# A change to a kernel

A Trainium2 kernel in raw Bass. Each change is traced through the code before it is run; then its result is given, and at the end why.

## The inputs

From the reference program:

~~~python
kernel_name = 'mk_vit_tower_postln_d1_tok_img1024_r4_bcb6dd'
~~~

The reference program's inputs, by name, type and shape:

~~~text
x: float32 [16, 3, 96, 96]
L0_tok_W: float32 [256, 768]
L0_tok_b: float32 [256]
L0_tok_cls_token: float32 [1, 1, 256]
L0_tok_pos_embedding: float32 [1, 37, 256]
L0_attn_ln1_g: float32 [256]
L0_attn_ln1_b: float32 [256]
L0_attn_ln2_g: float32 [256]
L0_attn_ln2_b: float32 [256]
L0_attn_q_U: float32 [256, 16, 48]
L0_attn_q_V: float32 [16, 48, 16]
L0_attn_q_b: float32 [16, 16]
L0_attn_k_U: float32 [256, 16, 48]
L0_attn_k_V: float32 [16, 48, 16]
L0_attn_k_b: float32 [16, 16]
L0_attn_v_U: float32 [256, 16, 48]
L0_attn_v_V: float32 [16, 48, 16]
L0_attn_v_b: float32 [16, 16]
L0_attn_out_U: float32 [256, 192]
L0_attn_out_V: float32 [192, 256]
L0_attn_out_b: float32 [256]
L0_attn_fc1_U: float32 [256, 128]
L0_attn_fc1_V: float32 [128, 1024]
L0_attn_fc1_b: float32 [1024]
L0_attn_fc2_U: float32 [1024, 128]
L0_attn_fc2_V: float32 [128, 256]
L0_attn_fc2_b: float32 [256]
L0_ffn_gate_w: float32 [15, 256]
L0_ffn_fc1_w: float32 [15, 512, 256]
L0_ffn_fc1_b: float32 [15, 512]
L0_ffn_geglu_mult: float32 [15, 256]
L0_ffn_fc2_w: float32 [15, 256, 256]
L0_ffn_fc2_b: float32 [15, 256]
L0_ffn_s_fc1_w: float32 [1024, 256]
L0_ffn_s_fc1_b: float32 [1024]
L0_ffn_s_geglu_mult: float32 [512]
L0_ffn_s_fc2_w: float32 [256, 512]
L0_ffn_s_fc2_b: float32 [256]
~~~

## The kernel

This version passes the check below. Parts that the changes do not touch are left out, as marked.

~~~python
from contextlib import ExitStack
import numpy as np
import concourse.bass as bass
from concourse import mybir
F32 = mybir.dt.float32
F32R = mybir.dt.float32r
BF16 = mybir.dt.bfloat16
ACT = mybir.ActivationFunctionType
ALU = mybir.AluOpType
AX = mybir.AxisListType
P = 128
B, CH, IMG, PATCH = 16, 3, 96, 16
NPATCH = (IMG // PATCH) ** 2
S = NPATCH + 1
T = B * S
NH = 2
HB = B // NH
HT = T // NH
HP = HB * NPATCH
D = 256
DC = D // P
KP = CH * PATCH * PATCH // P
H, DH, R = 16, 16, 48
HC = P // DH
R_OUT, RO = 192, 96
R_MLP = 128
FI = 4 * D
FIC = FI // P
E, TOPK, F, FS = 15, 3, 256, 512
NS = FS // F
NE = NS + E
# ... lines 32 to 34 left out
G3 = 3
NG = (H + G3 - 1) // G3
PAIRS = B // 2
QB = 64
QROWS = QB + S
# ... lines 40 to 47 stand in the diff
def _col(n):
    global _v
    _v += n
    return _v - n
C_TOKB, C_POS, C_CLS = _col(DC), _col(DC * S), _col(DC)
C_LN1G, C_LN1B, C_LN2G, C_LN2B = _col(DC), _col(DC), _col(DC), _col(DC)
C_QB, C_KB, C_VB, C_OUTB = _col(DC), _col(DC), _col(DC), _col(DC)
# ... lines 55 to 61 stand in the diff
    ctx = ExitStack()
    with ctx:
        def sb(name, shape, dt=F32):
            return ctx.enter_context(nc.sbuf_tensor(name, shape, dt))
        def sem(name):
            return ctx.enter_context(nc.semaphore(name))
# ... lines 68 to 71 left out
        vec = sb("vec_sb", [P, NVEC])
        cst = sb("cst_sb", [P, NCST])
        ident, ones_d = cst[:, C_ID:C_ID + P], cst[:, C_ONES:C_ONES + P]
# ... lines 75 to 78 left out
        h0 = sb("h0", [P, DC, T])
# ... lines 80 to 82 left out
        kT = sb("kT", [P, DC, T])
        h3 = sb("h3", [P, DC, T])
# ... lines 85 to 88 left out
        ou_sb = sb("ou_sb", [RO, 2, D])
        ov_sb = sb("ov_sb", [RO, 2, D])
# ... lines 91 to 98 stand in the diff
        dsc, prob = (soft_mem[:, i * 2 * H * S:(i + 1) * 2 * H * S].rearrange("p (a h s) -> p a h s", a=2, h=H)
# ... lines 100 to 108 left out
        f1v = sb("f1v", [P, FI])
        f2u = sb("f2u", [P, FIC, R_MLP])
        f2v = sb("f2v", [P, D])
# ... lines 112 to 133 left out
        at = 2 * 2 * DC * HC * S
        kblk = ut_mem[:, 0:at].rearrange("p (a u c h s) -> p a u c h s", a=2, u=2, c=DC, h=HC)
        cT, h1, hs = (ut_mem[:, at + i * DC * T:at + (i + 1) * DC * T].rearrange("p (c t) -> p c t", c=DC)
                      for i in range(3))
        hm = pt_mem[:, 0:FIC * HT].rearrange("p (f t) -> p f t", f=FIC)
        gel = pt_mem[:, FIC * HT:(FIC + 2) * HT].rearrange("p (j t) -> p j t", j=2)
        z1 = tw_mem[:, 0:T].rearrange("p (n t) -> p n t", n=NH)
        z2 = tw_mem[:, T:2 * T].rearrange("p (n t) -> p n t", n=NH)
        ps = ctx.enter_context(nc.psum_tensor("ps", [P, 8, 512], F32))
        ld_patch = [sem(f"ld_patch{k}") for k in range(KP)]
        ld_cst, ld_vec, ld_out = sem("ld_cst"), sem("ld_vec"), sem("ld_out_w")
        ld_qkv = [sem(f"ld_qkv{i}") for i in range(3)]
        ld_mlp, ld_gate, ld_b2 = sem("ld_mlp"), sem("ld_gate"), sem("ld_b2")
        ld_exp = [sem("ld_exp0"), sem("ld_exp1")]
# ... lines 148 to 158 stand in the diff
        op_mm, op_done = sem("op_mm"), sem("op_done")
        sum_done = sem("sum_done")
        z1_mm, z1_done, hm_mm, hm_done = sem("z1_mm"), sem("z1_done"), sem("hm_mm"), sem("hm_done")
        z2_mm, z2_done, mo_mm, mo_done = sem("z2_mm"), sem("z2_done"), sem("mo_mm"), sem("mo_done")
        lg_mm, gt, top_done = sem("lg_mm"), sem("gate_chain"), sem("top_done")
        gt_exp = sem("gate_exp")
        xs_hi, xs_lo = sem("xs_hi"), sem("xs_lo")
        w1_hi_done, w2_hi_done, w1_lo_done, w2_lo_done = sem("w1_hi"), sem("w2_hi"), sem("w1_lo"), sem("w2_lo")
        small_done = sem("small_done")
        g_mm, x_mm, gel_done, t1_done, t2_done = sem("g_mm"), sem("x_mm"), sem("gel_done"), sem("t1_done"), sem("t2_done")
# ... lines 169 to 180 stand in the diff
            return nc.tensor.matmul(o, w, x, start=start, stop=stop)
        def weight3(w, o, w_h, w_l, x_h, x_l, first, last):
            mm(o, w(w_h), x_h, start=first, stop=False)
# ... lines 184 to 196 stand in the diff
        def over_experts(fori, expert):
            expert(0, 0, 0)
# ... lines 199 to 207 left out
        def _(sp):
# ... lines 209 to 218 left out
            sp.dma_start(f1u[:, :], fc1_u).then_inc(ld_mlp, 16)
            sp.dma_start(f1v[:, :], fc1_v).then_inc(ld_mlp, 16)
            sp.dma_start(f2u[:, :], fc2_u).then_inc(ld_mlp, 16)
            sp.dma_start(f2v[:, :], fc2_v).then_inc(ld_mlp, 16)
            sp.dma_start(gw[:, :], gate).then_inc(ld_gate, 16)
            sp.dma_start(b2_sb[:, :], b2).then_inc(ld_b2, 16)
            def expert(e, par, turn):
                if not (isinstance(e, int) and e < 2):
                    sp.wait_ge(small_done, e - 1)
                sp.dma_start(stage[:, par], experts[bass.ds(e * P, P), :]).then_inc(ld_exp[par], 16)
                if isinstance(e, int) and e == 1:
                    sp.wait_ge(gt, GATE_STEPS)
                    for q in range(4):
                        rows = comb_dram.rearrange("e (t q c) -> e t q c", q=4, c=32)[:, :, q, :]
                        sp.dma_start(rows, combT[32 * q:32 * q + NE, :, :]).then_inc(st_comb, 16)
                    sp.wait_ge(st_comb, 64)
                    sp.dma_start(comb17[:, :], comb_dram[:, 0:T]).then_inc(ld_c17, 16)
                if not (isinstance(e, int) and e < 2):
                    sp.wait_ge(t2_done, 4 * (e - 1))
                    sp.dma_start(cb[:, par], comb_dram[bass.ds(e, 1), 0:T].to_broadcast([P, T])) \
# ... lines 239 to 246 stand in the diff
        def _(pool):
# ... lines 248 to 261 stand in the diff
                if not (isinstance(p, int) and p < 2):
# ... lines 263 to 274 left out
            stage_values(0, 0)
# ... lines 276 to 283 stand in the diff
            for n in range(NH):
                pool.wait_ge(op_done, DC * (n + 1))
                pool.tensor_tensor(half(hs, n), half(h0, n), half(h1, n), ALU.add).then_inc(sum_done, 1)
# ... lines 287 to 300 left out
        def _(act):
            def squares(ln, n):
                act.wait_ge(ln.cen, n + 1)
# ... lines 304 to 321 stand in the diff
            def w1_hi(e, par, turn):
                act.wait_ge(ld_exp[par], 16 * (turn + 1))
                if not (isinstance(e, int) and e < 2):
                    act.wait_ge(x_mm, 4 * (e - 1))
                nc.scalar.activation(w_hi[:, par, 0:W1C], stage[:, par, 0:W1C], ACT.Copy).then_inc(w1_hi_done, 1)
            def w2_hi(e, par, turn):
                if not (isinstance(e, int) and e < 2):
                    act.wait_ge(y_mm, 4 * (e - 1))
                nc.scalar.activation(w_hi[:, par, W1C:W1C + W2C], stage[:, par, W1C:W1C + W2C],
                                     ACT.Copy).then_inc(w2_hi_done, 1)
# ... lines 332 to 344 stand in the diff
                for i, (dst, bias, done) in ((0, (qT, C_QB, q_done)), (2, (vT, C_VB, vt_done))):
# ... lines 346 to 350 left out
            def stage_queries(p, par):
                if not (isinstance(p, int) and p < 2):
                    act.wait_ge(s_mm, p - 1)
                nc.scalar.activation(qst[:, par], qT[:, :, bass.ds(p * (2 * S), 2 * S)], ACT.Copy) \
                    .then_inc(q_staged, 1)
            def exps(p, par):
                act.wait_ge(s_cen, p + 1)
                if not (isinstance(p, int) and p < 2):
                    act.wait_ge(tr_mm, p - 1)
                    act.wait_ge(s_sum, p - 1)
                nc.scalar.activation(prob[0:QROWS, par], dsc[0:QROWS, par], ACT.Exp,
                                     scale=DH ** -0.5).then_inc(s_exp, 1)
            def context_out(p):
                act.wait_ge(ct_mm, p + 1)
                nc.scalar.activation(
                    cT[:, :, bass.ds(p * (2 * S), 2 * S)].rearrange("p c (u s) -> p c u s", u=2),
                    ps[:, 7, 256:256 + DC * P].rearrange("p (c u s) -> p c u s", c=DC, u=2)[:, :, :, 0:S],
                    ACT.Copy).then_inc(ct_done, 1)
            act.wait_ge(q_done, 4)
# ... lines 370 to 379 stand in the diff
                    nc.scalar.activation(pT[:, k * G3:(k + 1) * G3].rearrange("p g q -> p (g q)"),
                                         ps[0:G3 * S, 4 + k, 0:G3 * QROWS], ACT.Copy).then_inc(tr_done, 1)
                act.wait_ge(v_mm, p + 1)
# ... lines 383 to 414 stand in the diff
                    act.wait_ge(y_mm, k - 3)
                nc.scalar.activation(a_hi[:, u], t2[:, u % 2], ACT.Copy).then_inc(ah_done, 1)
            def expert(e, par, turn):
                for u in range(4):
                    k = e * 4 + u
                    j = u % 2
                    act.wait_ge(g_mm, k + 1)
                    if not (isinstance(k, int) and k < 2):
                        act.wait_ge(t1_done, k - 1)
                    if u == 0:
# ... lines 425 to 435 stand in the diff
                    if u == 2 and more:
                        w2_hi(e + 1, 1 - par, turn + par)
# ... lines 438 to 446 stand in the diff
            nc.vector.memset(lg[:, :, :], -1.0).then_inc(init_done, 1)
            dve.wait_ge(ld_cst, 16)
            nc.vector.tensor_copy(ident_bf[:, :], cst[:, C_ID:C_ID + S]).then_inc(init_done, 1)
# ... lines 450 to 456 left out
            for n in range(NH):
                for c in range(DC):
                    dve.wait_ge(emb_mm, 2 * n + c + 1)
                    hv = h0[:, c, :].rearrange("p (b s) -> p b s", b=B)
                    nc.vector.scalar_tensor_tensor(
# ... lines 462 to 465 left out
                        ALU.add, ALU.add).then_inc(emb_done, 1)
            def centre(ln, n, src):
# ... lines 468 to 489 stand in the diff
                    dve.wait_ge(pr_mm, g + 1)
                    nc.vector.tensor_scalar(kT[:, c, n * HT:(n + 1) * HT], ps[:, proj_bank(g), 0:HT],
# ... lines 492 to 498 left out
            def centred(p, par):
                if not (isinstance(p, int) and p < 2):
                    dve.wait_ge(s_exp, p - 1)
                dve.wait_ge(s_max, p + 1)
                nc.vector.tensor_tensor(
                    dsc[0:QROWS, par].rearrange("p (c h) s -> p c h s", c=DC), by_head(par),
                    mx[0:QROWS, par].rearrange("p (c h) -> p c h", c=DC).unsqueeze(3)
                    .to_broadcast([QROWS, DC, HC, S]), ALU.subtract).then_inc(s_cen, 1)
            def sums(p, par):
                dve.wait_ge(s_exp, p + 1)
# ... lines 509 to 610 stand in the diff
                                        ALU.subtract).then_inc(al_done, 1)
            def expert(e, par, turn):
                for u in range(4):
# ... lines 614 to 631 left out
                    if not (isinstance(k, int) and k < 2):
                        dve.wait_ge(al_done, k - 1)
# ... lines 634 to 641 stand in the diff
                dve.wait_ge(y_mm, 4 * (NE - 1) + 2 * n + 2)
                for c in range(DC):
                    nc.vector.tensor_tensor(hs[:, c, n * HT:(n + 1) * HT], ps[:, 2 * n + c, 0:HT],
# ... lines 645 to 668 stand in the diff
                for c in range(DC):
                    for j in range(4):
                        last = mm(ps[32 * j:32 * (j + 1), i, c * D:(c + 1) * D],
                                  vb_sb[:, i, 4 * c + j], ut_sb[:, i, 4 * c + j])
                last.then_inc(cmp_mm, 1)
            def weight_transposed(i):
                pe.wait_ge(wt_out, i + 1)
                for k in range(DC):
                    for c in range(DC):
# ... lines 678 to 683 stand in the diff
                    for c in range(DC):
                        last = mm(ps[:, 2 * n + c, 0:HP], tw_sb[:, k, c * P:(c + 1) * P],
# ... lines 686 to 693 left out
            var(ln1, 0)
# ... lines 695 to 712 stand in the diff
                            pe.wait_ge(q_done, 2)
                            pe.wait_ge(k_done, 2)
                        for k in range(DC):
                            last = mm(ps[:, proj_bank(g), 0:HT], wqkv[:, i, k, c * P:(c + 1) * P],
# ... lines 717 to 723 stand in the diff
# ... lines 724 to 741 left out
# ... lines 742 to 748 stand in the diff
                    hh = min(G3, H - g * G3)
                    at = PSLOT[g] % G3 * QROWS
# ... lines 751 to 757 left out
                for u in range(2):
                    for c in range(DC):
                        last = nc.tensor.transpose(
                            ps[0:G3 * S, 6, u * D + c * P:u * D + (c + 1) * P],
                            vst[:, par, c, u], ident)
# ... lines 763 to 770 stand in the diff
                for u in range(2):
                    for g in range(NG):
                        hh = min(G3, H - g * G3)
                        last = mm(ps[QB * u:QB * u + S, 7, g * G3 * DH:(g * G3 + hh) * DH],
# ... lines 775 to 817 stand in the diff
# ... lines 818 to 832 left out
            def expert(e, par, turn):
                for u in range(4):
                    k = e * 4 + u
                    n, j = u // 2, u % 2
                    if u == 0:
                        pe.wait_ge(w1_lo_done, e + 1)
# ... lines 839 to 844 stand in the diff
                        pe.wait_ge(t1_done, k - 1)
                    for which, done in ((1, g_mm), (0, x_mm)):
                        for c in range(DC):
                            at = c * 2 * F + which * F + j * P
                            last = weight3(lambda w: w[:, par, at:at + P],
                                           ps[:, 4 + 2 * j + (1 - which), 0:HT], w_hi, w_lo,
# ... lines 851 to 857 stand in the diff
                    if u >= 2:
                        down(k - 2, u - 2, par, first=isinstance(e, int) and e == 0 and u == 2,
                             last_one=isinstance(e, int) and e == NE - 1 and u == 3)
                    elif not (isinstance(e, int) and e == 0):
                        down(k - 2, u + 2, 1 - par, first=isinstance(e, int) and e == 1 and u == 0)
# ... lines 863 to 869 left out
            over_experts(pe.Fori, expert)
# ... lines 871 to 879 stand in the diff
    a = a.reshape((a.shape[0] // P, P) + a.shape[1:])
    return np.ascontiguousarray(np.moveaxis(a, 0, 1))
def kernel(**inputs):
# ... lines 883 to 896 left out
# ... lines 897 to 903 stand in the diff
# ... lines 904 to 925 left out
    mult = np.concatenate([a["ffn_s_geglu_mult"].reshape(NS, F), a["ffn_geglu_mult"]])
# ... lines 927 to 939 left out
    comb_dram = nc.dram_tensor("comb_dram", (NE, TPAD), F32, kind="Internal").ap()
# ... lines 941 to 943 left out
~~~

## The check

Each version is built for the chip and then run in the instruction-level simulator with its race detector on. The run must end, and the outputs must be finite and agree with the reference within bounds. A version can fail by a data race, a semaphore race, a deadlock, NaN or inf, wrong values, a read of memory that it has not written, or a refusal by the build. The simulator fills memory that was never written with NaN and refuses most reads of bytes that still belong to an earlier tile. The race detector takes semaphore waits and drains, with what follows from them, as order. Queue order serves between TensorE's matmuls and transposes, except in the row-tile case below; on another engine it does not order a compute instruction's write after an earlier compute instruction's read, whatever the distance. It also counts as data races, when nothing orders them, two engines on one PSUM bank and 32-partition quadrant, reads included; two matmuls from different row tiles of one tiling mode into one bank and quadrant; and two Pool instructions in which different Q7 cores both read or both write the same 16 partitions, the cores being counted from each operand's start partition. A wait on an engine's compute instruction covers its earlier compute instructions. Most reads of SBUF or PSUM bytes last written under another tensor's name are refused, padding included.

## Change 1, to the kernel above

~~~diff
--- before.py
+++ after.py
@@ -40,8 +40,13 @@
 PSLOT = (0, 1, 2, 4, 5, 3)
 TT = 5
 LAST = T - (TT - 1) * P
+SQ = 32
+NQ = P // SQ
+QT = HT // NQ
 TPAD = TT * P
 EPS = 1e-5
+OP_BANK = (0, 4)
+HM_BANK, Z2_BANK, MO_BANK = 6, 4, 2
 GATE_STEPS = 9
 LOG_COLS = 20
 _v = 0
@@ -55,7 +60,7 @@
 C_FC1B, C_FC2B = _col(FIC), _col(DC)
 NVEC = _v
 _v = 0
-C_ID, C_ONES, C_BLK, C_GRP, C_CAUS = _col(P), _col(P), _col(HC), _col(DC * G3), _col(HC * S)
+C_ID, C_ONES, C_SEL, C_BLK, C_GRP, C_CAUS = _col(P), _col(P), _col(P), _col(HC), _col(DC * G3), _col(HC * S)
 NCST = _v
 def vit_tower_kernel(nc, patches, tok_w, vecs, csts, ut, vblk, out_u, out_v, fc1_u, fc1_v, fc2_u, fc2_v,
                      gate, experts, b2, out, comb_dram):
@@ -91,8 +96,9 @@
         wo = sb("wo", [P, DC, D])
         xc = sb("ln_xc", [P, NH, DC, HT])
         sq = sb("ln_sq", [P, NH, DC, HT])
-        sd = sb("ln_sd", [P, NH, HT])
-        rs = sb("ln_rs", [P, NH, HT])
+        sd = sb("ln_sd", [P, NH, QT])
+        rs = sb("ln_rs", [P, NH, QT])
+        fill = sb("fill", [P, HT], BF16)
         qst = sb("qst", [P, 2, DC, 2 * S])
         vst = sb("vst", [P, 2, DC, 2, G3 * S])
         soft_mem = sb("soft_mem", [P, 4 * H * S])
@@ -148,11 +154,12 @@
         ld_cb = [sem("ld_cb0"), sem("ld_cb1")]
         ld_c17 = sem("ld_c17")
         st_comb, st_out = sem("st_comb"), sem("st_out")
+        fill_done = sem("fill_done")
         init_done, warmed = sem("init_done"), sem("warmed")
         emb_mm, emb_done = sem("emb_mm"), sem("emb_done")
         cmp_mm, wt_out, wt_mm, cmp_done = sem("cmp_mm"), sem("wt_out"), sem("wt_mm"), sem("cmp_done")
         pr_mm, q_done, k_done, vt_done = sem("proj_mm"), sem("q_done"), sem("k_done"), sem("vt_done")
-        staged, q_staged, v_staged = sem("staged"), sem("q_staged"), sem("v_staged")
+        staged, k11_staged, q_staged, v_staged = sem("staged"), sem("k11_staged"), sem("q_staged"), sem("v_staged")
         s_mm, s_max, s_cen, s_exp, s_sum, s_rec = (sem(n) for n in ("s_mm", "s_max", "s_cen", "s_exp", "s_sum", "s_rec"))
         v_mm, v_done, tr_mm, tr_done = sem("v_mm"), sem("v_done"), sem("tr_mm"), sem("tr_done")
         pv_mm, cx_done, ct_mm, ct_done = sem("pv_mm"), sem("cx_done"), sem("ct_mm"), sem("ct_done")
@@ -169,12 +176,13 @@
         ah_done, al_done, y_mm = sem("ah_done"), sem("al_done"), sem("y_mm")
         y_done = sem("y_done")
         class Norm:
-            def __init__(self, name, mean_bank, var_bank):
-                self.mean_bank, self.var_bank = mean_bank, var_bank
+            def __init__(self, name, *banks):
+                self.banks = banks
                 self.mean, self.cen, self.sq = sem(name + "_mean"), sem(name + "_cen"), sem(name + "_sq")
                 self.var, self.sd, self.rs = sem(name + "_var"), sem(name + "_sd"), sem(name + "_rs")
-                self.out, self.aff = sem(name + "_out"), sem(name + "_aff")
-        ln1, ln2, ln3, ln4 = Norm("ln1", 4, 6), Norm("ln2", 4, 6), Norm("ln3", 0, 4), Norm("ln4", 4, 6)
+                self.bc, self.out, self.aff = sem(name + "_bc"), sem(name + "_out"), sem(name + "_aff")
+        ln1, ln2, ln3, ln4 = Norm("ln1", 6, 7), Norm("ln2", 2, 3), Norm("ln3", 0, 1), Norm("ln4", 4, 5)
+        VAR = 384
         def half(t, n):
             return t[:, :, n * HT:(n + 1) * HT]
         def mm(o, w, x, start=True, stop=True):
@@ -184,13 +192,18 @@
             mm(o, w(w_h), x_l, start=False, stop=False)
             return mm(o, w(w_l), x_h, start=False, stop=last)
         def over_pairs(fori, turn):
-            turn(0, 0, True)
+            turn(0, 0, 3)
             with fori(0, 2) as i:
-                turn(i * 2 + 1, 1, True)
-                turn(i * 2 + 2, 0, True)
-            turn(5, 1, True)
-            turn(6, 0, False)
-            turn(7, 1, False)
+                turn(i * 2 + 1, 1, 3)
+                turn(i * 2 + 2, 0, 3)
+            turn(5, 1, 2)
+            turn(6, 0, 1)
+            turn(7, 1, 0)
+        def keys_block(eng, p, par, u, c):
+            return eng.tensor_tensor(
+                kblk[:, par, u, c],
+                kT[:, c, bass.ds(p * (2 * S) + u * S, S)].unsqueeze(1).to_broadcast([P, HC, S]),
+                cst[:, C_BLK:C_BLK + HC].unsqueeze(2).to_broadcast([P, HC, S]), ALU.mult)
         def after(eng, semaphore, count):
             if not (isinstance(count, int) and count == 0):
                 eng.wait_ge(semaphore, count)
@@ -239,8 +252,8 @@
                         .then_inc(ld_cb[par], 16)
             over_experts(sp.Fori, expert)
             for n in range(NH):
-                sp.wait_ge(ln4.out, n + 1)
-                for c in range(DC):
+                for c in range(DC):
+                    sp.wait_ge(ln4.out, DC * n + c + 1)
                     sp.dma_start(out[c * P:(c + 1) * P, n * HT:(n + 1) * HT], sq[:, n, c]).then_inc(st_out, 16)
             sp.wait_ge(st_out, 16 * NH * DC)
         @block.gpsimd
@@ -248,14 +261,8 @@
             def stage_keys(p, par):
                 if not (isinstance(p, int) and p < 2):
                     pool.wait_ge(s_mm, p - 1)
-                t0 = p * (2 * S)
-                for u in range(2):
-                    for c in range(DC):
-                        pool.tensor_tensor(
-                            kblk[:, par, u, c],
-                            kT[:, c, bass.ds(t0 + u * S, S)].unsqueeze(1).to_broadcast([P, HC, S]),
-                            cst[:, C_BLK:C_BLK + HC].unsqueeze(2).to_broadcast([P, HC, S]),
-                            ALU.mult).then_inc(staged, 1)
+                for u, c in ((0, 0), (0, 1), (1, 0)):
+                    keys_block(nc.gpsimd, p, par, u, c).then_inc(staged, 1)
             def stage_values(p, par):
                 if isinstance(p, int):
                     pool.wait_ge(vt_done, 2 if p < PAIRS // 2 else 4)
@@ -276,8 +283,8 @@
             stage_values(1, 1)
             pool.wait_ge(k_done, 4)
             pool.wait_ge(vt_done, 4)
-            def turn(p, par, more):
-                if more:
+            def turn(p, par, ahead):
+                if ahead >= 2:
                     stage_keys(p + 2, par)
                     stage_values(p + 2, par)
             over_pairs(pool.Fori, turn)
@@ -304,18 +311,13 @@
                 nc.scalar.activation(sq[:, n], xc[:, n], ACT.Square).then_inc(ln.sq, 1)
             def std(ln, n):
                 act.wait_ge(ln.var, n + 1)
-                nc.scalar.activation(sd[:, n], ps[:, ln.var_bank + n, 0:HT], ACT.Sqrt,
+                nc.scalar.activation(sd[:, n], ps[:, ln.banks[n], VAR:VAR + QT], ACT.Sqrt,
                                      bias=eps_t[:, 0:1]).then_inc(ln.sd, 1)
             def warm(function):
                 nc.scalar.activation(warm_t[:, 0:1], eps_t[:, 0:1], function).then_inc(warmed, 1)
-            def norm_act(ln):
-                squares(ln, 0)
-                squares(ln, 1)
-                std(ln, 0)
-                std(ln, 1)
             def affine_act(ln, n, gamma, beta):
-                act.wait_ge(ln.out, n + 1)
-                for c in range(DC):
+                for c in range(DC):
+                    act.wait_ge(ln.out, DC * n + c + 1)
                     nc.scalar.activation(xn[:, c, n * HT:(n + 1) * HT], sq[:, n, c], ACT.Identity,
                                          bias=vec[:, beta + c:beta + c + 1],
                                          scale=vec[:, gamma + c:gamma + c + 1]).then_inc(ln.aff, 1)
@@ -332,13 +334,16 @@
             act.wait_ge(ld_vec, 16)
             act.wait_ge(init_done, 2)
             warm(ACT.Sqrt)
-            norm_act(ln1)
-            affine_act(ln1, 0, C_LN1G, C_LN1B)
-            affine_act(ln1, 1, C_LN1G, C_LN1B)
+            squares(ln1, 0)
+            squares(ln1, 1)
+            std(ln1, 0)
+            std(ln1, 1)
             for i in range(3):
                 act.wait_ge(wt_mm, i + 1)
                 nc.scalar.activation(wqkv[:, i].rearrange("p c d -> p (c d)"), ps[:, i, :], ACT.Copy) \
                     .then_inc(cmp_done, 1)
+            affine_act(ln1, 0, C_LN1G, C_LN1B)
+            affine_act(ln1, 1, C_LN1G, C_LN1B)
             act.wait_ge(cmp_mm, 4)
             nc.scalar.activation(wo[:, :].rearrange("p c d -> p (c d)"), ps[:, 3, :], ACT.Copy).then_inc(cmp_done, 1)
             for n in range(NH):
@@ -370,10 +375,8 @@
             stage_queries(0, 0)
             stage_queries(1, 1)
             exps(0, 0)
-            exps(1, 1)
-            def turn(p, par, more):
-                if more:
-                    stage_queries(p + 2, par)
+            stage_queries(2, 0)
+            def turn(p, par, ahead):
                 act.wait_ge(tr_mm, p + 1)
                 after(act, pv_mm, p)
                 for k in range(2):
@@ -383,32 +386,45 @@
                 after(act, pv_mm, p)
                 nc.scalar.activation(v3[:, :].rearrange("p u d -> p (u d)"), ps[0:G3 * S, 6, :], ACT.Copy) \
                     .then_inc(v_done, 1)
+                if ahead >= 1:
+                    exps(p + 1, 1 - par)
+                if ahead >= 3:
+                    stage_queries(p + 3, 1 - par)
                 if not (isinstance(p, int) and p == 0):
                     context_out(p - 1)
-                if more:
-                    exps(p + 2, par)
             over_pairs(act.Fori, turn)
+            warm(ACT.Sqrt)
+            squares(ln2, 0)
             context_out(PAIRS - 1)
+            std(ln2, 0)
+            affine_act(ln2, 0, C_LN2G, C_LN2B)
+            for e in range(2):
+                w1_hi(e, e, 0)
+                w2_hi(e, e, 0)
+                if e == 0:
+                    squares(ln2, 1)
+            std(ln2, 1)
+            def mlp_gelu(g):
+                f = g % FIC
+                act.wait_ge(hm_mm, g + 1)
+                nc.scalar.activation(hm[:, f], ps[:, HM_BANK + g % 2, 0:HT], ACT.Gelu_apprx_tanh,
+                                     bias=vec[:, C_FC1B + f:C_FC1B + f + 1]).then_inc(hm_done, 1)
+            for g in range(NH * FIC):
+                mlp_gelu(g)
+                if g == 1:
+                    affine_act(ln2, 1, C_LN2G, C_LN2B)
+                if g == 13:
+                    squares(ln3, 0)
             warm(ACT.Sqrt)
-            norm_act(ln2)
-            affine_act(ln2, 0, C_LN2G, C_LN2B)
-            affine_act(ln2, 1, C_LN2G, C_LN2B)
-            for n in range(NH):
-                for f in range(FIC):
-                    act.wait_ge(hm_mm, FIC * n + f + 1)
-                    if n == 1 and f == 0:
-                        act.wait_ge(z2_mm, 1)
-                    nc.scalar.activation(hm[:, f], ps[:, 2 + f % 2, 0:HT], ACT.Gelu_apprx_tanh,
-                                         bias=vec[:, C_FC1B + f:C_FC1B + f + 1]).then_inc(hm_done, 1)
-                if n == 0:
-                    for e in range(2):
-                        w1_hi(e, e, 0)
-                        w2_hi(e, e, 0)
-            warm(ACT.Sqrt)
-            norm_act(ln3)
-            for n in range(NH):
+            std(ln3, 0)
+            def input_hi(n):
                 act.wait_ge(ln3.aff, n + 1)
                 nc.scalar.activation(half(x_hi, n), half(h3, n), ACT.Copy).then_inc(xs_hi, 1)
+            input_hi(0)
+            squares(ln3, 1)
+            std(ln3, 1)
+            warm(ACT.Gelu)
+            input_hi(1)
             def act_hi(k, u):
                 act.wait_ge(t2_done, k + 1)
                 if not (isinstance(k, int) and k < 4):
@@ -425,11 +441,12 @@
                         act.wait_ge(small_done, e + 1)
                     nc.scalar.activation(gel[:, u % 2], ps[:, 4 + 2 * (u % 2), 0:HT], ACT.Gelu,
                                          bias=small[:, par, j:j + 1]).then_inc(gel_done, 1)
-                    if isinstance(k, int) and k == 0:
+                    if not (isinstance(k, int) and k == 0):
+                        act_hi(k - 1, (u - 1) % 4)
+                    if isinstance(k, int) and k == 3:
                         act.wait_ge(gt, 2)
                         nc.scalar.activation(lg[:, :, 0:E], lg[:, :, 0:E], ACT.Exp).then_inc(gt_exp, 1)
-                    else:
-                        act_hi(k - 1, (u - 1) % 4)
+                        warm(ACT.Gelu)
                     more = not (isinstance(e, int) and (e == 0 or e == NE - 1))
                     if u == 0 and more:
                         w1_hi(e + 1, 1 - par, turn + par)
@@ -438,9 +455,13 @@
             over_experts(act.Fori, expert)
             act_hi(4 * NE - 1, 3)
             warm(ACT.Sqrt)
-            norm_act(ln4)
+            squares(ln4, 0)
+            std(ln4, 0)
+            squares(ln4, 1)
+            std(ln4, 1)
         @block.vector
         def _(dve):
+            nc.vector.memset(fill[:, :], 0.0).then_inc(fill_done, 1)
             nc.vector.memset(eps_t[:, :], EPS).then_inc(init_done, 1)
             nc.vector.memset(ones_t[:, :], 1.0).then_inc(init_done, 1)
             nc.vector.memset(comb[:, :, :], 1.0).then_inc(init_done, 1)
@@ -468,22 +489,25 @@
                 dve.wait_ge(ln.mean, n + 1)
                 nc.vector.tensor_tensor(
                     xc[:, n], half(src, n),
-                    ps[:, ln.mean_bank + n, 0:HT].unsqueeze(1).to_broadcast([P, DC, HT]),
+                    ps[:, ln.banks[n], 0:HT].unsqueeze(1).to_broadcast([P, DC, HT]),
                     ALU.subtract).then_inc(ln.cen, 1)
-            def scale(ln, n, dst):
+            def inverse_std(ln, n):
                 dve.wait_ge(ln.sd, n + 1)
                 nc.vector.reciprocal(rs[:, n], sd[:, n]).then_inc(ln.rs, 1)
-                dve.wait_ge(ln.rs, n + 1)
-                dve.wait_ge(ln.var, n + 1)
-                nc.vector.tensor_tensor(dst, xc[:, n], rs[:, n].unsqueeze(1).to_broadcast([P, DC, HT]),
-                                        ALU.mult).then_inc(ln.out, 1)
+            def scale(ln, n):
+                dve.wait_ge(ln.bc, n + 1)
+                for c in range(DC):
+                    nc.vector.tensor_tensor(sq[:, n, c], xc[:, n, c], ps[:, ln.banks[n], 0:HT],
+                                            ALU.mult).then_inc(ln.out, 1)
             centre(ln1, 0, h0)
             centre(ln1, 1, h0)
             for i in range(3):
                 dve.wait_ge(cmp_mm, i + 1)
                 nc.vector.tensor_copy(wT[:, i].rearrange("p c d -> p (c d)"), ps[:, i, :]).then_inc(wt_out, 1)
-            scale(ln1, 0, sq[:, 0])
-            scale(ln1, 1, sq[:, 1])
+            inverse_std(ln1, 0)
+            inverse_std(ln1, 1)
+            scale(ln1, 0)
+            scale(ln1, 1)
             for n in range(NH):
                 for c in range(DC):
                     g = 6 * n + 2 + c
@@ -509,102 +533,128 @@
                 nc.vector.tensor_reduce(sm[0:QROWS, par], prob[0:QROWS, par], AX.X, ALU.add).then_inc(s_sum, 1)
                 dve.wait_ge(s_sum, p + 1)
                 nc.vector.reciprocal(rsm[0:QROWS, par], sm[0:QROWS, par]).then_inc(s_rec, 1)
+            def key_block(p, par):
+                if not (isinstance(p, int) and p < 2):
+                    dve.wait_ge(s_mm, p - 1)
+                keys_block(nc.vector, p, par, 1, 1).then_inc(k11_staged, 1)
+            dve.wait_ge(k_done, 4)
+            key_block(0, 0)
+            key_block(1, 1)
             for p in range(2):
                 maxima(p, p)
                 centred(p, p)
+            key_block(2, 0)
             sums(0, 0)
-            def turn(p, par, more):
-                if not (isinstance(p, int) and p == PAIRS - 1):
+            def attention_out(n):
+                for c in range(DC):
+                    dve.wait_ge(op_mm, 2 * n + c + 1)
+                    nc.vector.scalar_tensor_tensor(
+                        h1[:, c, n * HT:(n + 1) * HT], ps[:, OP_BANK[n] + c, 0:HT],
+                        vec[:, C_OUTB + c:C_OUTB + c + 1],
+                        h0[:, c, n * HT:(n + 1) * HT], ALU.add, ALU.add).then_inc(op_done, 1)
+            def turn(p, par, ahead):
+                if ahead >= 3:
+                    key_block(p + 3, 1 - par)
+                if ahead >= 1:
                     sums(p + 1, 1 - par)
-                if more:
+                if ahead >= 2:
                     maxima(p + 2, par)
+                    centred(p + 2, par)
+                if ahead == 0:
+                    centre(ln2, 0, h1)
                 dve.wait_ge(s_rec, p + 1)
                 dve.wait_ge(pv_mm, p + 1)
                 after(dve, ct_mm, p)
                 nc.vector.tensor_tensor(
                     cx[0:QROWS], ps[0:QROWS, 7, 0:D].rearrange("p (h d) -> p h d", h=H),
                     rsm[0:QROWS, par].unsqueeze(2).to_broadcast([QROWS, H, DH]), ALU.mult).then_inc(cx_done, 1)
-                if more:
-                    centred(p + 2, par)
+                if ahead == 1:
+                    attention_out(0)
             over_pairs(dve.Fori, turn)
-            for n in range(NH):
-                for c in range(DC):
-                    dve.wait_ge(op_mm, 2 * n + c + 1)
+            inverse_std(ln2, 0)
+            scale(ln2, 0)
+            attention_out(1)
+            centre(ln2, 1, h1)
+            def mlp_out(n):
+                for c in range(DC):
+                    dve.wait_ge(mo_mm, 2 * n + c + 1)
                     nc.vector.scalar_tensor_tensor(
-                        h1[:, c, n * HT:(n + 1) * HT], ps[:, 2 * n + c, 0:HT], vec[:, C_OUTB + c:C_OUTB + c + 1],
-                        h0[:, c, n * HT:(n + 1) * HT], ALU.add, ALU.add).then_inc(op_done, 1)
-            centre(ln2, 0, h1)
-            centre(ln2, 1, h1)
-            scale(ln2, 0, sq[:, 0])
-            scale(ln2, 1, sq[:, 1])
-            for n in range(NH):
+                        hs[:, c, n * HT:(n + 1) * HT], ps[:, MO_BANK + c, 0:HT], vec[:, C_FC2B + c:C_FC2B + c + 1],
+                        hs[:, c, n * HT:(n + 1) * HT], ALU.add, ALU.add).then_inc(mo_done, 1)
+            def z1_out(n):
                 dve.wait_ge(z1_mm, n + 1)
                 nc.vector.tensor_copy(z1[:, n], ps[:, n, 0:HT]).then_inc(z1_done, 1)
+            def z2_out(n):
                 dve.wait_ge(z2_mm, n + 1)
-                nc.vector.tensor_copy(z2[:, n], ps[:, 4 + n, 0:HT]).then_inc(z2_done, 1)
-                dve.wait_ge(sum_done, n + 1)
-                for c in range(DC):
-                    dve.wait_ge(mo_mm, 2 * n + c + 1)
-                    nc.vector.scalar_tensor_tensor(
-                        hs[:, c, n * HT:(n + 1) * HT], ps[:, 6 + c, 0:HT], vec[:, C_FC2B + c:C_FC2B + c + 1],
-                        hs[:, c, n * HT:(n + 1) * HT], ALU.add, ALU.add).then_inc(mo_done, 1)
+                nc.vector.tensor_copy(z2[:, n], ps[:, Z2_BANK + n, 0:HT]).then_inc(z2_done, 1)
+            z1_out(0)
+            inverse_std(ln2, 1)
+            scale(ln2, 1)
+            z1_out(1)
+            z2_out(0)
+            dve.wait_ge(sum_done, NH)
+            mlp_out(0)
             centre(ln3, 0, hs)
+            z2_out(1)
+            mlp_out(1)
+            inverse_std(ln3, 0)
             centre(ln3, 1, hs)
             def scale_h3(n):
-                dve.wait_ge(ln3.sd, n + 1)
-                nc.vector.reciprocal(rs[:, n], sd[:, n]).then_inc(ln3.rs, 1)
-                dve.wait_ge(ln3.rs, n + 1)
-                nc.vector.tensor_tensor(half(h3, n), xc[:, n], rs[:, n].unsqueeze(1).to_broadcast([P, DC, HT]),
-                                        ALU.mult).then_inc(ln3.aff, 1)
-            scale_h3(0)
-            scale_h3(1)
-            for n in range(NH):
+                dve.wait_ge(ln3.bc, n + 1)
+                nc.vector.tensor_tensor(
+                    half(h3, n), xc[:, n], ps[:, ln3.banks[n], 0:HT].unsqueeze(1).to_broadcast([P, DC, HT]),
+                    ALU.mult).then_inc(ln3.aff, 1)
+            def input_lo(n):
                 dve.wait_ge(xs_hi, n + 1)
                 nc.vector.tensor_tensor(half(x_lo, n), half(h3, n), half(x_hi, n).bitcast(F32),
                                         ALU.subtract).then_inc(xs_lo, 1)
-            def routing():
-                step = [0]
-                def link(ins):
-                    ins.then_inc(gt, 1)
-                    step[0] += 1
-                def linked():
-                    dve.wait_ge(gt, step[0])
+            scale_h3(0)
+            input_lo(0)
+            inverse_std(ln3, 1)
+            scale_h3(1)
+            input_lo(1)
+            def link(ins):
+                ins.then_inc(gt, 1)
+            def softmax_start():
                 dve.wait_ge(lg_mm, 1)
                 lps = ps[:, 3, 0:TT * 16].rearrange("p (t e) -> p t e", t=TT)[:, :, 0:E]
                 link(nc.vector.tensor_reduce(g1[:, :], lps, AX.X, ALU.max))
-                linked()
+                dve.wait_ge(gt, 1)
                 link(nc.vector.tensor_tensor(lg[:, :, 0:E], lps, g1[:, :].unsqueeze(2).to_broadcast([P, TT, E]),
                                              ALU.subtract))
+            def softmax_end():
                 dve.wait_ge(gt_exp, 1)
                 link(nc.vector.tensor_reduce(g1[:, :], lg[:, :, 0:E], AX.X, ALU.add))
-                linked()
+                dve.wait_ge(gt, 3)
                 link(nc.vector.reciprocal(g2[:, :], g1[:, :]))
-                linked()
+                dve.wait_ge(gt, 4)
                 link(nc.vector.tensor_tensor(lg[:, :, 0:E], lg[:, :, 0:E],
                                              g2[:, :].unsqueeze(2).to_broadcast([P, TT, E]), ALU.mult))
-                linked()
+                dve.wait_ge(gt, 5)
                 for t in range(TT):
                     nc.vector.max(top[:, t], lg[:, t]).then_inc(top_done, 1)
+            def select():
                 dve.wait_ge(top_done, TT)
                 nc.vector.memset(top[:, :, TOPK:8], -1.0).then_inc(top_done, 1)
                 link(nc.vector.tensor_reduce(g1[:, :], top[:, :, 0:TOPK], AX.X, ALU.add))
-                linked()
                 dve.wait_ge(top_done, TT + 1)
                 for t in range(TT):
                     nc.vector.match_replace(rep[:, t], top[:, t], lg[:, t], 0.0).then_inc(top_done, 1)
+            def renorm():
+                dve.wait_ge(gt, 6)
                 nc.vector.tensor_scalar(g2[:, :], g1[:, :], 1e-20, None, ALU.add).then_inc(top_done, 1)
                 dve.wait_ge(top_done, 2 * TT + 2)
                 link(nc.vector.reciprocal(g1[:, :], g2[:, :]))
                 nc.vector.tensor_tensor(rep[:, :, 0:E], lg[:, :, 0:E], rep[:, :, 0:E], ALU.subtract) \
                     .then_inc(top_done, 1)
-                linked()
+                dve.wait_ge(gt, 7)
                 dve.wait_ge(top_done, 2 * TT + 3)
                 link(nc.vector.tensor_tensor(comb[:, :, NS:NE], rep[:, :, 0:E],
                                              g1[:, :].unsqueeze(2).to_broadcast([P, TT, E]), ALU.mult))
-                linked()
+                dve.wait_ge(gt, 8)
                 link(nc.vector.transpose(combT[:, :, :].rearrange("p t c -> p (t c)"),
                                          comb[:, :, :].rearrange("p t c -> p (t c)")))
-                assert step[0] == GATE_STEPS
+            routing = {2: softmax_start, 3: softmax_end, 4: select, 5: renorm}
             def act_lo(k, u):
                 dve.wait_ge(ah_done, k + 1)
                 nc.vector.tensor_tensor(a_lo[:, u], t2[:, u % 2], a_hi[:, u].bitcast(F32),
@@ -634,8 +684,8 @@
                     nc.vector.scalar_tensor_tensor(
                         t2[:, j], t1[:, j], small[:, par, 4 + j:5 + j], weight,
                         ALU.mult, ALU.mult).then_inc(t2_done, 1)
-                    if isinstance(k, int) and k == 0:
-                        routing()
+                    if isinstance(k, int) and k in routing:
+                        routing[k]()
                     if isinstance(k, int) and k == 4 * NE - 1:
                         add_input(0)
             def add_input(n):
@@ -645,24 +695,37 @@
                                             h3[:, c, n * HT:(n + 1) * HT], ALU.add).then_inc(y_done, 1)
             over_experts(dve.Fori, expert)
             act_lo(4 * NE - 1, 3)
+            centre(ln4, 0, hs)
             add_input(1)
-            centre(ln4, 0, hs)
+            inverse_std(ln4, 0)
             centre(ln4, 1, hs)
-            scale(ln4, 0, sq[:, 0])
-            scale(ln4, 1, sq[:, 1])
+            scale(ln4, 0)
+            inverse_std(ln4, 1)
+            scale(ln4, 1)
         @block.tensor
         def _(pe):
+            def keep_clock(bank, count):
+                for _ in range(count):
+                    mm(ps[:, bank, 0:HT], fill[:, 0:P], fill[:, :])
             def mean(ln, n, src, wait=None):
                 if wait:
                     pe.wait_ge(*wait)
                 for c in range(DC):
-                    last = mm(ps[:, ln.mean_bank + n, 0:HT], ones_d, src[:, c, n * HT:(n + 1) * HT], c == 0, c == DC - 1)
+                    last = mm(ps[:, ln.banks[n], 0:HT], ones_d, src[:, c, n * HT:(n + 1) * HT], c == 0, c == DC - 1)
                 last.then_inc(ln.mean, 1)
             def var(ln, n):
                 pe.wait_ge(ln.sq, n + 1)
                 for c in range(DC):
-                    last = mm(ps[:, ln.var_bank + n, 0:HT], ones_d, sq[:, n, c], c == 0, c == DC - 1)
+                    for q in range(NQ):
+                        last = mm(ps[SQ * q:SQ * (q + 1), ln.banks[n], VAR:VAR + QT], ones_d[:, 0:SQ],
+                                  sq[:, n, c, q * QT:(q + 1) * QT], c == 0, c == DC - 1)
                 last.then_inc(ln.var, 1)
+            def spread(ln, n):
+                pe.wait_ge(ln.rs, n + 1)
+                for q in range(NQ):
+                    rows = slice(SQ * q, SQ * (q + 1))
+                    last = mm(ps[:, ln.banks[n], q * QT:(q + 1) * QT], cst[rows, C_SEL:C_SEL + P], rs[rows, n])
+                last.then_inc(ln.bc, 1)
             def compose(i):
                 pe.wait_ge(ld_qkv[i], 32)
                 pe.wait_ge(emb_done, 3 + i)
@@ -678,6 +741,8 @@
                         last = nc.tensor.transpose(ps[:, i, k * D + c * P:k * D + (c + 1) * P],
                                                    wT[:, i, c, k * P:(k + 1) * P], ident)
                 last.then_inc(wt_mm, 1)
+            pe.wait_ge(fill_done, 1)
+            keep_clock(7, 12)
             for k in range(KP):
                 pe.wait_ge(ld_patch[k], 32)
                 for n in range(NH):
@@ -695,18 +760,22 @@
             var(ln1, 1)
             for i in range(3):
                 weight_transposed(i)
+            spread(ln1, 0)
+            spread(ln1, 1)
             pe.wait_ge(ld_out, 32)
             for c in range(DC):
                 for k in range(2):
                     last = mm(ps[:, 3, c * D:(c + 1) * D], ou_sb[:, k, c * P:(c + 1) * P], ov_sb[:, k], k == 0, k == 1)
             last.then_inc(cmp_mm, 1)
-            pe.wait_ge(ln1.sd, 2)
+            keep_clock(4, 4)
             pe.wait_ge(cmp_done, 3)
             for n in range(NH):
                 pe.wait_ge(ln1.aff, 2 * n + 2)
                 for i in range(3):
                     for c in range(DC):
                         g = 6 * n + 2 * i + c
+                        if g == 3:
+                            pe.wait_ge(ln1.out, 2 * DC)
                         if g == 4:
                             pe.wait_ge(cmp_done, 4)
                         if g == 8:
@@ -717,7 +786,8 @@
                                       xn[:, k, n * HT:(n + 1) * HT], k == 0, k == DC - 1)
                         last.then_inc(pr_mm, 1)
             def scores(p, par):
-                pe.wait_ge(staged, p * 4 + 4)
+                pe.wait_ge(staged, p * 3 + 3)
+                pe.wait_ge(k11_staged, p + 1)
                 pe.wait_ge(q_staged, p + 1)
                 if not (isinstance(p, int) and p < 2):
                     pe.wait_ge(s_cen, p - 1)
@@ -742,7 +812,12 @@
             scores(1, 1)
             pe.wait_ge(vt_done, 4)
             pe.wait_ge(k_done, 4)
-            def turn(p, par, more):
+            def output_projection(n, c):
+                for k in range(DC):
+                    last = mm(ps[:, OP_BANK[n] + c, 0:HT], wo[:, k, c * P:(c + 1) * P],
+                              cT[:, k, n * HT:(n + 1) * HT], k == 0, k == DC - 1)
+                last.then_inc(op_mm, 1)
+            def turn(p, par, ahead):
                 pe.wait_ge(s_exp, p + 1)
                 after(pe, tr_done, p * 2)
                 for g in range(NG):
@@ -763,8 +838,13 @@
                 last.then_inc(v_mm, 1)
                 if not (isinstance(p, int) and p == 0):
                     context_transposed(p - 1)
-                if more:
+                if ahead >= 2:
                     scores(p + 2, par)
+                if ahead == 1:
+                    pe.wait_ge(ct_done, PAIRS // 2)
+                    output_projection(0, 0)
+                if ahead == 0:
+                    mean(ln2, 0, h1, (op_done, 2))
                 pe.wait_ge(v_done, p + 1)
                 pe.wait_ge(tr_done, p * 2 + 2)
                 after(pe, ct_done, p)
@@ -775,43 +855,61 @@
                                   pT[0:hh * S, PSLOT[g], QB * u:QB * u + S],
                                   v3[0:hh * S, u, g * G3 * DH:(g * G3 + hh) * DH])
                 last.then_inc(pv_mm, 1)
+                if ahead == 1:
+                    output_projection(0, 1)
             over_pairs(pe.Fori, turn)
+            var(ln2, 0)
             context_transposed(PAIRS - 1)
+            spread(ln2, 0)
             pe.wait_ge(ct_done, PAIRS)
-            for n in range(NH):
-                for c in range(DC):
-                    for k in range(DC):
-                        last = mm(ps[:, 2 * n + c, 0:HT], wo[:, k, c * P:(c + 1) * P],
-                                  cT[:, k, n * HT:(n + 1) * HT], k == 0, k == DC - 1)
-                    last.then_inc(op_mm, 1)
-            mean(ln2, 0, h1, (op_done, 2))
-            mean(ln2, 1, h1, (op_done, 4))
-            var(ln2, 0)
-            var(ln2, 1)
-            pe.wait_ge(ld_mlp, 64)
-            for n in range(NH):
-                pe.wait_ge(ln2.aff, 2 * n + 2)
+            output_projection(1, 0)
+            output_projection(1, 1)
+            def first_low(n):
+                pe.wait_ge(ln2.aff, DC * (n + 1))
                 for k in range(DC):
                     last = mm(ps[:, n, 0:HT], f1u[:, k], xn[:, k, n * HT:(n + 1) * HT], k == 0, k == DC - 1)
                 last.then_inc(z1_mm, 1)
+            def hidden(g):
+                n, f = g // FIC, g % FIC
                 pe.wait_ge(z1_done, n + 1)
-                for f in range(FIC):
-                    if n * FIC + f >= 2:
-                        pe.wait_ge(hm_done, n * FIC + f - 1)
-                    mm(ps[:, 2 + f % 2, 0:HT], f1v[:, f * P:(f + 1) * P], z1[:, n]).then_inc(hm_mm, 1)
-                pe.wait_ge(ln2.sd, 2)
-                for f in range(FIC):
-                    pe.wait_ge(hm_done, n * FIC + f + 1)
-                    last = mm(ps[:, 4 + n, 0:HT], f2u[:, f], hm[:, f], f == 0, f == FIC - 1)
-                last.then_inc(z2_mm, 1)
+                if g >= 2:
+                    pe.wait_ge(hm_done, g - 1)
+                mm(ps[:, HM_BANK + g % 2, 0:HT], f1v[:, f * P:(f + 1) * P], z1[:, n]).then_inc(hm_mm, 1)
+            def second_low(g):
+                n, f = g // FIC, g % FIC
+                pe.wait_ge(hm_done, g + 1)
+                ins = mm(ps[:, Z2_BANK + n, 0:HT], f2u[:, f], hm[:, f], f == 0, f == FIC - 1)
+                if f == FIC - 1:
+                    ins.then_inc(z2_mm, 1)
+            def mlp_out(n):
                 pe.wait_ge(z2_done, n + 1)
-                for c in range(DC):
-                    if n:
-                        pe.wait_ge(mo_done, c + 1)
-                    mm(ps[:, 6 + c, 0:HT], f2v[:, c * P:(c + 1) * P], z2[:, n]).then_inc(mo_mm, 1)
-            mean(ln3, 0, hs, (mo_done, 2))
+                if n:
+                    pe.wait_ge(mo_done, 2)
+                for c in range(DC):
+                    mm(ps[:, MO_BANK + c, 0:HT], f2v[:, c * P:(c + 1) * P], z2[:, n]).then_inc(mo_mm, 1)
+            pe.wait_ge(ld_mlp, 64)
+            first_low(0)
+            mean(ln2, 1, h1, (op_done, 4))
+            hidden(0)
+            var(ln2, 1)
+            hidden(1)
+            spread(ln2, 1)
+            for g in range(2, NH * FIC):
+                hidden(g)
+                second_low(g - 2)
+                if g == 5:
+                    first_low(1)
+                if g == 10:
+                    mlp_out(0)
+                if g == 12:
+                    mean(ln3, 0, hs, (mo_done, 2))
+                if g == 15:
+                    var(ln3, 0)
+            second_low(NH * FIC - 2)
+            second_low(NH * FIC - 1)
+            mlp_out(1)
             mean(ln3, 1, hs, (mo_done, 4))
-            var(ln3, 0)
+            spread(ln3, 0)
             var(ln3, 1)
             def logits():
                 pe.wait_ge(ln3.aff, 2)
@@ -839,6 +937,8 @@
                         pe.wait_ge(w2_lo_done, e + 1)
                     if isinstance(e, int) and e == 0 and j == 0:
                         pe.wait_ge(xs_lo, n + 1)
+                    if isinstance(k, int) and k == 1:
+                        pe.wait_ge(hm_done, NH * FIC)
                     if isinstance(k, int) and k == 4:
                         pe.wait_ge(gt, 2)
                     if not (isinstance(k, int) and k < 2):
@@ -851,7 +951,9 @@
                                            x_hi[:, c, n * HT:(n + 1) * HT], x_lo[:, c, n * HT:(n + 1) * HT],
                                            c == 0, c == DC - 1)
                         last.then_inc(done, 1)
-                    if isinstance(k, int) and k == 0:
+                    if isinstance(k, int) and k == 1:
+                        spread(ln3, 1)
+                    if isinstance(k, int) and k == 2:
                         logits()
                     if isinstance(k, int) and k == 4 * (NE - 1):
                         second_biases()
@@ -871,9 +973,11 @@
             down(4 * NE - 2, 2, (NE - 1) % 2)
             mean(ln4, 0, hs, (y_done, 2))
             down(4 * NE - 1, 3, (NE - 1) % 2, last_one=True)
+            var(ln4, 0)
             mean(ln4, 1, hs, (y_done, 4))
-            var(ln4, 0)
+            spread(ln4, 0)
             var(ln4, 1)
+            spread(ln4, 1)
 def _features(a):
     a = np.asarray(a)
     a = np.moveaxis(a, -1, 0)
@@ -897,7 +1001,7 @@
     arrays["vecs"] = np.concatenate([c.reshape(P, -1) for c in cols], axis=1)
     p = np.arange(P)[:, None]
     arrays["csts"] = np.concatenate([
-        np.eye(P), np.full((P, P), 1.0 / D), (p // DH == np.arange(HC)[None, :]),
+        np.eye(P), np.full((P, P), 1.0 / D), np.tile(p % SQ == 0, (1, P)), (p // DH == np.arange(HC)[None, :]),
         ((np.arange(DC)[None, :, None] * HC + p[:, :, None] // DH) % G3 == np.arange(G3)).reshape(P, DC * G3),
         np.where(np.tile(np.arange(S), HC)[None, :] > p, -1e9, 0.0)], axis=1).astype(f32)
     us, vs = [], []
~~~

### Trace

1. Hunks in order.
   - Constants: SQ=32, NQ=4, QT=HT/4, OP_BANK, HM/Z2/MO banks; a new C_SEL column block in `cst`.
   - `sd` and `rs` shrink to [P, NH, QT]; new BF16 `fill`; new semaphores fill_done and k11_staged.
   - `Norm` gets one bank per half, `bc`, and VAR=384.
   - `over_pairs` passes 3/2/1/0. `keys_block` moves key block (1,1) from Pool to DVE.
   - SP waits ln4.out per chunk.
   - ACT: std reads columns VAR:VAR+QT. ln2/ln3/ln4 activations, staging and gelus are reordered; the gate Exp moves to k=3.
   - DVE: scale reads the broadcast from PSUM. Attention output, MLP output and input split are interleaved, and routing splits over k=2..5.
   - PE: `keep_clock`, quarter-wise `var`, new `spread`, interleaved output projection and MLP, new waits at k=1.
   - Host: csts gains `np.tile(p % SQ == 0, (1, P))`.

2. Sizes. B=16 and S=37 give T=592, HT=296, QT=74. VAR:VAR+QT is 384:458, inside the 512 fp32 columns of a bank and clear of mean columns 0:296. `fill` adds 592 bytes per partition and C_SEL 512. `sd` and `rs` together give back 2·2·222·4 = 3552. Space shrinks.

3. Does host order match `_col` order? Kernel: ID, ONES, SEL, BLK, GRP, CAUS. Host: eye, 1/D, sel, blk, grp, caus. They match, and C_SEL is P wide on both sides.

4. Is `fill` written before it is read? DVE's first instruction is `memset(fill...)` with fill_done, and PE does `pe.wait_ge(fill_done, 1)` before `keep_clock(7, 12)`. Output is fp32 PSUM, operands bf16 128x128 and 128x296. Bank 7 is next written by PE for the ln1 mean of half 1 with a start flag. The dummy results are zeros and nobody in the printed lines reads them.

5. `var`: for c in 0..1 and q in 0..3, output is `ps[32q:32q+32, bank, 384:458]`, weights `ones_d[:, 0:32]` with K=128 and M=32. Would a start flag for q clear another group's bits? The Trainium skill's PSUM page says a first matmul clears the bank over only the quadrants written, so q=1's start leaves quadrant 0 alone. The c=1 matmul of each quadrant accumulates correctly. All use the full 128 rows, so there is one row tile and only column tiles differ. Mean data in columns 0:296 survives, and it has been consumed already: var waits ln.sq, squares waits ln.cen, and centre is the DVE read of the bank.

6. std then reads 128 partitions × 74 columns. Partition p in quadrant q holds the variance of tokens 74q..74q+73. `inverse_std` waits ln.sd and writes `rs[:, n]`. Layout is consistent.

7. `spread`: after `pe.wait_ge(ln.rs, n + 1)`, four matmuls are issued with `rows = slice(SQ * q, SQ * (q + 1))`, weights `cst[rows, C_SEL:C_SEL + P]`, moving `rs[rows, n]`, output `ps[:, ln.banks[n], q * QT:(q + 1) * QT]`.
   - Values: each selector row is 1 only where p%32==0, so output column j of block q is rs[32q, j] on all 128 partitions. Arithmetic is right, and start flags on disjoint columns do no harm because nothing accumulates.
   - Placement for ln1, n=0: q=0 reads partitions 0:32, q=1 32:64, q=2 64:96, q=3 96:128. The contraction is 32 rows deep, so the row tiles are 0, 32, 64, 96, all with 128 output columns, hence one tiling mode.
   - Destination: all four write partitions 0:128 of bank 6, columns 0:74, 74:148, 148:222, 222:296. Same bank, all four quadrants.

8. Question: does anything order those four? No wait stands inside the q loop; the only increment is `last.then_inc(ln.bc, 1)` after the fourth. TensorE queue order is the only candidate. The Trainium skill's PSUM page states that different row tiles cannot access one PSUM bank at the same time and that software must synchronise them; two such writes raise a collision at four or more columns per matmul. Here each writes 74. The tensor engine page adds that matmuls on distinct row groups start about 4 ns apart. In-order start and completion is therefore no separation, and the check's own rule excepts row tiles from queue order. Disjoint columns do not help, because the conflict is by bank and quadrant. This is unordered on every schedule, first met at `spread(ln1, 0)`.

9. Does anything else in the passing lines already rely on such a form? The composition matmuls `ps[32 * j:32 * (j + 1), ...]` read their operands from row 0 for every j and c, so there is one row tile, which avoids it. The transposes and value products start at row 0. `spread` is the only printed place with shifted input rows into one shared bank and full-height output.

10. Attention. Scores wait `staged` 3p+3 and `k11_staged` p+1. For p=0: Pool gives 3, DVE gives 1. At turn p=0, ahead=3, DVE does key_block(3,1), waiting s_mm ≥ 2, which PE supplied with scores(1,1) before its turns. At p=4, ahead is 3 from `turn(i * 2 + 2, 0, 3)` with i=1, giving block 7, the last. Eight blocks are 0, 1, 2 outside and 3..7 inside. Counts agree.

11. Attention tail. PE at p=6 waits ct_done ≥ 4. ACT's turn p does context_out(p-1), so three are done after turn 3 and four after turn 4. No cycle. At p=7 PE waits op_done 2, which DVE supplies in turn 6 with attention_out(0), needing op_mm 2 from PE's turn 6. It closes.

12. Routing. Links: 2 in start, 3 in end, 1 in select, 3 in renorm, total 9 = GATE_STEPS. ACT's Exp at k=3 waits gt 2, given by DVE at k=2 after lg_mm, which PE issues at k=2. DVE at k=3 waits gt_exp. PE at k=4 waits gt 2 before bank 3 is reused. No cycle. SP's gt wait at e==1 comes after the stage 1 load is issued.

13. MLP. Hidden g uses banks 6 and 7 with hm_done g-1. second_low(g-2) waits hm_done g-1, one behind, satisfiable. hm slot reuse: gelu g=8 writes hm[:,0] after hm_mm 9, issued by PE after second_low(5), which covers second_low(0). At k=1 PE waits hm_done 16 before writing bank 6 for the experts.

14. Weighing. Values, counts and layout trace as right throughout the printed lines. The certain fault is the four row-tiled matmuls of `spread`, repeated for every norm and half, writing one bank and all its quadrants with no semaphore between them. The race detector is expected to report a PSUM race at ln1, before any later stage.

Verdict before the run: it fails with a data race (chance of passing: 6 in 100).

### Result

The version failed with a data race.

~~~text
PsumBankConflict: PSUM bank conflict (core 0): PE WRITE(ps) and the earlier PE WRITE(ps) both use PSUM bank 6, partitions 0-31, and nothing orders them: the earlier instruction is PE instruction #93 and engine PE is only synchronized with PE instructions through #72. PSUM collision: two Tensor Engine matmuls from different row tiles (stationary operands at SBUF partitions 0 and 32, tiling mode 32x128) write the same PSUM bank quadrant (partitions 0-127 and 0-127) without ordering. The PE array runs different row tiles of one tiling mode concurrently; on trn2 this is NRT error 1004 (PSUM_COLLISION) at 4 or more fp32 columns per matmul and silently wrong sums at 1-2 columns.
Prior Instruction I-1394 :  PE Matmult wait:S[ln1_rs]>=1 out=[dt.float32@ps_set+3072:[[4096, 128], [1, 74]]] in=[dt.float32@ln_rs_set:[[148, 32], [1, 74]], dt.float32@cst_sb_set+256:[[694, 32], [1, 128]]] start_tensor_calc=True stop_tensor_calc=True tile_size=(32, 128) tile_position=(0, 0) 
Current Instruction I-1395 :  PE Matmult out=[dt.float32@ps_set+3146:[[4096, 128], [1, 74]]] in=[dt.float32@ln_rs_set+4736:[[148, 32], [1, 74]], dt.float32@cst_sb_set+22464:[[694, 32], [1, 128]]] start_tensor_calc=True stop_tensor_calc=True tile_size=(32, 128) tile_position=(32, 0) 
~~~

## Trying a fix

Step 8 found this fault. The conflicting PE writes are q=0 and q=1 of `spread(ln1, 0)`: tile positions (0, 0) and (32, 0), 74 columns each, bank 6. A repair needs one row tile: full 128-row operands with a selector per quarter, curing all `spread` calls.

~~~diff
--- before.py
+++ after.py
@@ -61,5 +61,5 @@
 NVEC = _v
 _v = 0
-C_ID, C_ONES, C_SEL, C_BLK, C_GRP, C_CAUS = _col(P), _col(P), _col(P), _col(HC), _col(DC * G3), _col(HC * S)
+C_ID, C_ONES, C_SEL, C_BLK, C_GRP, C_CAUS = _col(P), _col(P), _col(NQ * P), _col(HC), _col(DC * G3), _col(HC * S)
 NCST = _v
 def vit_tower_kernel(nc, patches, tok_w, vecs, csts, ut, vblk, out_u, out_v, fc1_u, fc1_v, fc2_u, fc2_v,
@@ -724,6 +724,6 @@
                 pe.wait_ge(ln.rs, n + 1)
                 for q in range(NQ):
-                    rows = slice(SQ * q, SQ * (q + 1))
-                    last = mm(ps[:, ln.banks[n], q * QT:(q + 1) * QT], cst[rows, C_SEL:C_SEL + P], rs[rows, n])
+                    last = mm(ps[:, ln.banks[n], q * QT:(q + 1) * QT],
+                              cst[:, C_SEL + q * P:C_SEL + (q + 1) * P], rs[:, n])
                 last.then_inc(ln.bc, 1)
             def compose(i):
@@ -1002,5 +1002,6 @@
     p = np.arange(P)[:, None]
     arrays["csts"] = np.concatenate([
-        np.eye(P), np.full((P, P), 1.0 / D), np.tile(p % SQ == 0, (1, P)), (p // DH == np.arange(HC)[None, :]),
+        np.eye(P), np.full((P, P), 1.0 / D), np.repeat(p == SQ * np.arange(NQ)[None, :], P, axis=1),
+        (p // DH == np.arange(HC)[None, :]),
         ((np.arange(DC)[None, :, None] * HC + p[:, :, None] // DH) % G3 == np.arange(G3)).reshape(P, DC * G3),
         np.where(np.tile(np.arange(S), HC)[None, :] > p, -1e9, 0.0)], axis=1).astype(f32)
~~~

All four matmuls now contract 128 rows in one row tile, so queue order serves. Selector q has ones only in row 32q; every row of `rs` is written, so the other products are zero. `cst` grows by 1536 bytes per partition, within the 2448 that the change freed. The main risk is a hidden fault after ln1, in the reordered attention, MLP or expert stages, where left-out bank choices matter. Passing is more likely than not. Chance of passing: 80 in 100.

The patched version deadlocked.

~~~text
DeadlockException: Deadlock detected!
simulate(): machine quiescent with 42 timeline(s) still parked — deadlock:
  core 0 I-1079: parked on SemWait { wait: SyncWait { sync_type: semaphore, id: 177, ant_name: Some("gel_done"), wait_mode: sem_ge_imm, wait_value: Some(6), wait_reg: None }, receive_overhead_ns: 7 }
  core 0 I-1081: parked on DeviceAcquire { device: Engine { engine: DVE, component: WAIT_STAGE }, role: OTHER, parts: DeviceParts { mask: 65535, mode: 0 } }
  core 0 I-1083: parked on DeviceAcquire { device: Engine { engine: DVE, component: WAIT_STAGE }, role: OTHER, parts: DeviceParts { mask: 65535, mode: 0 } }
  core 0 I-2059: parked on DeviceAcquire { device: Engine { engine: PE, component: WAIT_STAGE }, role: OTHER, parts: DeviceParts { mask: 65535, mode: 0 } }
[cut]
~~~

### A second try, on top of the first

The bank conflict is gone; its cause and patch were right, and a second fault it hid now shows. The message, cut after four timelines, parks a wait for `gel_done` 6: DVE's unit k=5. `routing` puts `renorm`, which supplies steps 7 to 9 of `gt`, behind that unit. At k=4, after its Gelu and `act_hi(3)`, ACT enters `w1_hi(e + 1, ...)` for expert 2 and waits for the second load counted by `ld_exp[0]`. SP issues that load only after its e == 1 block, which waits for `gt` 9. So ACT waits on SP, SP on DVE, and DVE on the Gelu of k=5 behind ACT's wait. Step 12 missed this. The repair must finish `gt` by DVE's k=4, so `renorm` joins `select` there; the split over 2, 3 and 4 stays.

~~~diff
--- before.py
+++ after.py
@@ -641,5 +641,4 @@
                 for t in range(TT):
                     nc.vector.match_replace(rep[:, t], top[:, t], lg[:, t], 0.0).then_inc(top_done, 1)
-            def renorm():
                 dve.wait_ge(gt, 6)
                 nc.vector.tensor_scalar(g2[:, :], g1[:, :], 1e-20, None, ALU.add).then_inc(top_done, 1)
@@ -655,5 +654,5 @@
                 link(nc.vector.transpose(combT[:, :, :].rearrange("p t c -> p (t c)"),
                                          comb[:, :, :].rearrange("p t c -> p (t c)")))
-            routing = {2: softmax_start, 3: softmax_end, 4: select, 5: renorm}
+            routing = {2: softmax_start, 3: softmax_end, 4: select}
             def act_lo(k, u):
                 dve.wait_ge(ah_done, k + 1)
~~~

At k=4 DVE needs `gel_done` 5, which ACT gives before `w1_hi`, and the rest of the routing waits only on DVE's own `gt` and `top_done`. `gt` then reaches 9, SP stores the gates and loads expert 2, and ACT goes on to the Gelu of k=5. The link count stays 9 and no memory is added. The remaining risk is a fault in the later expert or ln4 stages, or a race reported only when the run ends. Chance of passing: 85 in 100.

The patched version passed the check.

The last run confirms that `gt` reaches 9 in time and that nothing later stops the program; it was not run on a chip. Both patches cure their faults. The second takes back one part of the change, the separate place of `renorm` at k=5; the rest of the split stays. That DVE's wait on `gel_done` 6 belongs to k=5, and that its wait at k=4 needs only 5, rests on left-out lines and fits the message. So does the turn number that makes ACT's wait on `ld_exp[0]` one for the second load. The printed part of the message names only the wait on `gel_done`; the waits of ACT and SP in the cycle are read from the code.

Both tries put their repair too strictly. The first says that a repair needs one row tile, but a semaphore wait between the four matmuls, or a separate bank for each, would also keep them apart. The second says that `gt` must be finished by k=4, but SP issuing the load for expert 2 before its wait for `gt` would also break this cycle.

## Why change 1 failed

The case turns on row tiles. Queue order holds between TensorE matmuls but not across row tiles of one tiling mode that share a bank and quadrant; the Trainium skill's PSUM page and the check agree on this. Before the change there was no `spread`: `scale` read a full-width `rs` from SBUF, and the norm matmuls spanned all 128 rows. A chip would be harmed: each matmul writes 74 columns, and the skill page gives error 1004 from 4 columns upward.

The second fault follows another rule: a semaphore count that an engine waits for must not depend, through any chain of waits on other engines, on work placed behind that wait in the same engine's program order. Before the change the whole of `routing()` ran at k=0, so `gt` 9 never depended on the Gelu of k=5.

The trace in hindsight. The deciding step for the first fault was 8, resting on the placement in step 7; both hold.

Recounted: 3552 bytes given back, `staged` 3 with `k11_staged` 1, key blocks 3 to 7 inside the turns, nine `gt` links, sixteen `hm_done`. These numbers hold.

Step 12 is false where it says "No cycle". It rightly noted that SP's `gt` wait follows the stage 1 load, but did not follow the load for expert 2, which comes after that wait and which ACT needs before its Gelu for k=5. Step 14 overlooked this as well when it called the rest right. The first failing run stopped at ln1 and hid the deadlock; the run of the first try reached it.

The patched version keeps the attention and MLP lines of the change, and its pass bears out steps 10, 11 and 13 in the simulator.

To carry over. When a matmul is split by input partitions into row tiles, list each piece's row tile with its PSUM bank and quadrants. Two row tiles of one tiling mode that write one bank and quadrant need a semaphore wait or an explicit drain between them, even with disjoint columns; otherwise give them separate banks, or put them in one row tile, as a full-height contraction does. When a chain of steps is spread over later loop turns, follow its last count through every engine that waits for it, loads included.
